# A change to a kernel

A Trainium2 kernel in raw Bass. Each change is traced through the code before it is run; then its result is given, and at the end why.

## The inputs

From the reference program:

~~~python
kernel_name = 'mk_hybrid_d4_jaxref_r8_c849c6'
~~~

The reference program's inputs, by name, type and shape:

~~~text
L0_attn_a_x: float32 [2, 1024, 128]
L0_attn_a_Wq: float32 [128, 128]
L0_attn_a_bq: float32 [128]
L0_attn_a_Wk: float32 [128, 128]
L0_attn_a_bk: float32 [128]
L0_attn_a_Wv: float32 [128, 128]
L0_attn_a_bv: float32 [128]
L0_attn_a_Wo: float32 [128, 128]
L0_attn_a_bo: float32 [128]
L0_attn_b_Wq: float32 [128, 128]
L0_attn_b_Wk: float32 [128, 32]
L0_attn_b_Wv: float32 [128, 32]
L0_attn_b_Wo: float32 [128, 128]
L0_ffn_w1: float32 [128, 512]
L0_ffn_b1: float32 [512]
L0_ffn_w2: float32 [512, 128]
L0_ffn_b2: float32 [128]
L1_attn_a_ln1_w: float32 [128]
L1_attn_a_ln1_b: float32 [128]
L1_attn_a_conv_w: float32 [128, 1, 4]
L1_attn_a_conv_b: float32 [128]
L1_attn_a_qk_w: float32 [128, 128]
L1_attn_a_v_w: float32 [128, 128]
L1_attn_a_g_w: float32 [128, 128]
L1_attn_a_g_b: float32 [128]
L1_attn_a_o_w: float32 [128, 128]
L1_attn_a_onorm_w: float32 [128]
L1_attn_a_onorm_b: float32 [128]
L1_attn_a_gamma_attn: float32 [16, 1, 1]
L1_attn_a_ln2_w: float32 [128]
L1_attn_a_ln2_b: float32 [128]
L1_attn_a_gate_w: float32 [512, 128]
L1_attn_a_up_w: float32 [512, 128]
L1_attn_a_down_w: float32 [128, 512]
L1_attn_a_gamma1: float32 [128]
L1_attn_a_gamma2: float32 [128]
L1_attn_b_Wq: float32 [128, 128]
L1_attn_b_bq: float32 [128]
L1_attn_b_Wk: float32 [128, 128]
L1_attn_b_bk: float32 [128]
L1_attn_b_Wv: float32 [128, 128]
L1_attn_b_bv: float32 [128]
L1_attn_b_Wo: float32 [128, 128]
L1_attn_b_bo: float32 [128]
L1_ffn_wqkv: float32 [2, 128, 1536]
L1_ffn_q_scale: float32 [2, 64]
L1_ffn_k_scale: float32 [2, 64]
L1_ffn_wo: float32 [2, 512, 128]
L1_ffn_ln_g: float32 [2, 128]
L1_ffn_ln_b: float32 [2, 128]
L1_ffn_w1: float32 [2, 128, 682]
L1_ffn_b1: float32 [2, 682]
L1_ffn_w2: float32 [2, 341, 128]
L1_ffn_b2: float32 [2, 128]
L2_attn_a_Wq: float32 [128, 128]
L2_attn_a_bq: float32 [128]
L2_attn_a_Wk: float32 [128, 128]
L2_attn_a_bk: float32 [128]
L2_attn_a_Wv: float32 [128, 128]
L2_attn_a_bv: float32 [128]
L2_attn_a_Wo: float32 [128, 128]
L2_attn_a_bo: float32 [128]
L2_attn_b_ln_g: float32 [128]
L2_attn_b_ln_b: float32 [128]
L2_attn_b_sq_w: float32 [128, 128]
L2_attn_b_sq_b: float32 [128]
L2_attn_b_srw_w: float32 [128, 128]
L2_attn_b_srw_b: float32 [128]
L2_attn_b_res_scale: float32 [1]
L2_attn_b_in_proj_w: float32 [128, 512]
L2_attn_b_conv_w: float32 [256, 4]
L2_attn_b_conv_b: float32 [256]
L2_attn_b_x_proj_w: float32 [256, 40]
L2_attn_b_dt_w: float32 [8, 256]
L2_attn_b_dt_b: float32 [256]
L2_attn_b_A_log: float32 [256, 16]
L2_attn_b_D: float32 [256]
L2_attn_b_out_proj_w: float32 [256, 128]
L2_ffn_W_fc: float32 [512, 128]
L2_ffn_ln_w: float32 [512]
L2_ffn_ln_b: float32 [512]
L2_ffn_W_proj: float32 [128, 512]
L3_attn_a_Wq: float32 [8, 128, 128]
L3_attn_a_bq: float32 [8, 128]
L3_attn_a_Wk: float32 [8, 128, 128]
L3_attn_a_bk: float32 [8, 128]
L3_attn_a_Wv: float32 [8, 128, 128]
L3_attn_a_bv: float32 [8, 128]
L3_attn_a_Wo: float32 [8, 128, 128]
L3_attn_a_bo: float32 [8, 128]
L3_attn_a_g1: float32 [8, 128]
L3_attn_a_be1: float32 [8, 128]
L3_attn_a_g2: float32 [8, 128]
L3_attn_a_be2: float32 [8, 128]
L3_attn_a_W1: float32 [8, 128, 512]
L3_attn_a_c1: float32 [8, 512]
L3_attn_a_W2: float32 [8, 512, 128]
L3_attn_a_c2: float32 [8, 128]
L3_attn_a_gf: float32 [128]
L3_attn_a_bef: float32 [128]
L3_attn_b_theta_log: float32 [64]
L3_attn_b_nu_log: float32 [64]
L3_attn_b_gamma_log: float32 [64]
L3_attn_b_B_re: float32 [64, 128]
L3_attn_b_B_im: float32 [64, 128]
L3_attn_b_C_re: float32 [128, 64]
L3_attn_b_C_im: float32 [128, 64]
L3_attn_b_D: float32 [128]
L3_ffn_ln1_scale: float32 [128]
L3_ffn_ln1_shift: float32 [128]
L3_ffn_wq: float32 [128, 128]
L3_ffn_wk: float32 [128, 128]
L3_ffn_wv: float32 [128, 128]
L3_ffn_wo: float32 [128, 128]
L3_ffn_bo: float32 [128]
L3_ffn_ln2_scale: float32 [128]
L3_ffn_ln2_shift: float32 [128]
L3_ffn_gate_w: float32 [128, 8]
L3_ffn_w1: float32 [8, 128, 256]
L3_ffn_w2: float32 [8, 128, 256]
L3_ffn_w3: float32 [8, 256, 128]
~~~

## The kernel

This version passes the check below. Parts that the changes do not touch are left out, as marked.

~~~python
import numpy as np
import concourse.bass as bass
from concourse import mybir
from contextlib import ExitStack
F32 = mybir.dt.float32
BF16 = mybir.dt.bfloat16
I32 = mybir.dt.int32
ACT = mybir.ActivationFunctionType
ALU = mybir.AluOpType
AX = mybir.AxisListType
PLAN = ["L0a", "L0f", "L0b", "L0f", "L1a", "L1f0", "L1f1", "L1b", "L1f0", "L1f1", "L2a", "L2f", "L2m", "L2f",
        "L3a0", "L3a1", "L3a2", "L3a3", "L3a4", "L3a5", "L3a6", "L3a7", "L3f", "L3l", "L3f"]
# ... lines 13 to 59 left out
def xpos_tables():
# ... lines 61 to 67 left out
    rows = np.arange(128) % 32
    sg = np.where(np.arange(128) % 64 < 32, -1.0, 1.0)[:, None]
    cos, sin, sc = np.cos(fr).T[rows], np.sin(fr).T[rows] * sg, scale.T[rows]
    return [a.astype(np.float32) for a in (8 * cos * sc, 8 * sin * sc, cos / sc, sin / sc)]
def rows(a):
# ... lines 73 to 89 left out
def layout(sec, i):
# ... lines 91 to 118 left out
        two = lambda v: np.concatenate([v, v])[:, None]
# ... lines 120 to 139 left out
    if sec in ("L1b", "L2a"):
        p = {"L1b": "L1_attn_b_", "L2a": "L2_attn_a_"}[sec]
        o = {"L1b": HEADS, "L2a": np.arange(128)}[sec]
        return [("wq", 128, lambda: i[p + "Wq"].T[:, o]), ("wk", 128, lambda: i[p + "Wk"].T[:, o]), ("wv", 128, lambda: i[p + "Wv"].T),
                ("wo", 128, lambda: i[p + "Wo"].T), ("bv", 128, lambda: rows(i[p + "bv"][None, :])),
# ... lines 145 to 149 left out
    if sec == "L2m":
        p = "L2_attn_b_"
        out = [("sq_w", 128, lambda: i[p + "sq_w"]), ("srw_w", 128, lambda: i[p + "srw_w"]), ("in", 512, lambda: i[p + "in_proj_w"]),
               ("xp", 80, lambda: kt(i[p + "x_proj_w"])), ("dtw", 256, lambda: rows(i[p + "dt_w"])),
# ... lines 154 to 175 left out
        two = lambda n: np.concatenate([i[p + n], i[p + n]])[:, None]
# ... lines 177 to 184 left out
    at, where = 0, {}
# ... lines 186 to 196 left out
        self.flags, self.name, self.line, self.at = flags, name, None, {}
    def up(self, key=None, by=1):
        self.line = self.flags.line_of(self.name)
        self.line[1] += by
        self.at[key] = self.newest()
        return (self.line[0], by)
    def also(self, key):
        self.at[key] = self.newest()
    def on(self, key):
        return (None, 0) if COUNTING[0] else self.at[key]
# ... lines 207 to 210 left out
class Flags:
    def __init__(self, nc, ctx):
        self.nc, self.ctx, self.all, self.lines, self.engine = nc, ctx, {}, {}, None
# ... lines 214 to 222 left out
    def restart(self):
        for line in self.lines.values():
# ... lines 225 to 232 left out
        self.e, self.seen = e, {}
    def wait_ge(self, sem, value):
        if self.seen.get(id(sem), 0) < value:
            self.seen[id(sem)] = value
            self.e.wait_ge(sem, value)
# ... lines 238 to 244 left out
def attention_order(causal):
# ... lines 246 to 252 left out
    for n, (k, qc, kti, nk) in enumerate(units):
        begin.setdefault((k, qc), 2 * n)
    lead, total = 0, 0
    for p in pairs:
        total += wide(p)
        lead = max(lead, total - rate * (begin[p[0], p[1] // 4] - 7))
    out, waiting, taken = [], [], [0]
    def put(kind, banks, *args):
        out.append((kind, taken[0]) + args)
        taken[0] += banks
    def settle(now):
        for item in sorted([x for x in waiting if x[0] <= now], key=lambda x: x[0]):
            waiting.remove(item)
            put(*item[1:])
    issued, n = 0, 0
    def maxima(until, now):
        nonlocal issued, n
        while n < len(pairs) and issued + wide(pairs[n]) / 2 <= until:
            k, i, rr, k0 = pairs[n]
            put("max", 2, *pairs[n])
            issued += wide(pairs[n])
            n += 1
            if i % 2 and rr and (n == len(pairs) or pairs[n][0:3] != (k, i, rr)):
                waiting.append((now + 4, "rows", 1, k, i))
            if now < 0:
                now += 1
                settle(now)
    maxima(lead, -1000)
    rest = [x[0] for x in waiting]
    for z, x in enumerate(list(waiting)):
        waiting[z] = (x[0] - max(rest) + 4,) + x[1:]
    for h in range(halves):
        u, p2 = divmod(h, 2)
        maxima(lead + rate * (h + 1), h)
        put("front", 0, u, p2)
        if p2 and u:
            put("back", 0, u - 1)
            k, qc, kti, nk = units[u - 1]
            if kti == nk - 1:
                waiting.append((h + 2, "finish", 1, k, qc))
                if (k, qc) == (3, 1):
                    for c in range(2):
                        waiting.append((h + 6 + 4 * c, "turn", 1, c))
                        waiting.append((h + 9 + 4 * c, "out", 1, c))
        settle(h)
    put("back", 0, len(units) - 1)
    settle(halves + 100)
    put("finish", 1, 7, 1)
    for c in (2, 3):
        put("turn", 1, c)
    for c in (2, 3):
        put("out", 1, c)
    return out
def program(nc, plan, wall, half, pad, xin, out):
    where, _ = places(plan)
    ctx = ExitStack()
    with ctx:
        def sb(name, n):
            return ctx.enter_context(nc.sbuf_tensor(name, [128, n], F32))
        SLOT = max(where[s][1] for s in plan)
        X = sb("X", 2048)
        CS = sb("CS", where["CST"][1])
        WS = [sb("WS0", SLOT), sb("WS1", SLOT)]
        AR = sb("AR", 12 * 2048 + 1024)
        H16 = ctx.enter_context(nc.sbuf_tensor("H16", [128, 1320], BF16))
# ... lines 318 to 323 stand in the diff
        PS = ctx.enter_context(nc.psum_tensor("PS", [128, 4096], F32))
        F = Flags(nc, ctx)
        x_done = [F.x0, F.x1, F.x2, F.x3]
        w_in = [F.w_in0, F.w_in1]
        swap_in = [F.swap_in0, F.swap_in1, F.swap_in2, F.swap_in3]
        qk_in = [F.qk_in0, F.qk_in1, F.qk_in2]
        free = {}
        order = {causal: attention_order(causal) for causal in (False, True)}
        units_of = {causal: attention_units(causal) for causal in (False, True)}
        def bank(k, n=512):
            return PS[:, 512 * k:512 * k + n]
        def slot(k, n=512):
            return TP[:, 512 * k:512 * k + n]
        def big(k, n=1):
            return AR[:, 2048 * k:2048 * (k + n)]
        def C(name):
            o, n = where["CST"][2][name]
            return CS[:, o:o + n]
        H = {"I": H16[:, 0:128], "LOWQ": H16[:, 128:256], "LOWK": H16[:, 256:384], "BAND": H16[:, 384:512], "BAND0": H16[:, 512:640],
             "EXP8": H16[0:48, 640:768], "EXP64": H16[0:24, 768:1280], "J8": H16[0:24, 1280:1288], "J32": H16[0:96, 1288:1320]}
        cs = lambda c: slice(512 * c, 512 * c + 512)
        ts_ = lambda t: slice(128 * t, 128 * t + 128)
        def weights(s):
            names = where[plan[s]][2]
            return lambda n: WS[s % 2][:, names[n][0]:names[n][0] + names[n][1]]
        def x_ready(s, c):
            if s < 0:
                return F.x_in.on("x")
            if plan[s] == "L1f0":
                return F.geglu_x.on((s, c))
            return x_done[c].on(s)
        def mm(e, o, *pairs):
            for n, (l, r) in enumerate(pairs):
                t = e.matmul(o, l, r, start=(n == 0), stop=(n == len(pairs) - 1))
            return t
        def stt(e, o, a, s, b, f1, f2):
            return e.scalar_tensor_tensor(out=o, in0=a, scalar=s, in1=b, op0=f1, op1=f2)
        def copy(e, o, i):
            return e.activation(o, i, ACT.Copy, scale=1.0)
        def ln_pe(e, w, k, src, ready, chunks, A, B, sq=(0, 1, 2, 3), gap=0):
            for c in chunks:
                for t in ready(c):
                    w.wait_ge(*t)
                w.wait_ge(*free[A[c]])
                for i in range(4):
                    if len(chunks) == 4:
                        t = mm(e, bank(A[c])[:, ts_(i)], (src[:, ts_(4 * c + i)], C("C")))
                    else:
                        t = e.transpose(bank(A[c])[:, ts_(i)], src[:, ts_(4 * c + i)], C("I"))
                t.then_inc(*F.ln_turned.up((k, c)))
                free[A[c]] = F.ln_normal.on((k, c))
            for _ in range(2 + gap):
                yield
            for c in chunks:
                w.wait_ge(*F.ln_normal.on((k, c)))
                w.wait_ge(*free[B[c]])
                for i in range(4):
                    t = e.transpose(bank(B[c])[:, ts_(i)], slot_of(sq[c])[:, ts_(i)], C("I"))
                t.then_inc(*F.ln_back.up((k, c)))
                free[B[c]] = F.ln_out.on((k, c))
            yield
        def tiles4(a):
            return a.rearrange("p (i n) -> p i n", i=4)
        def ln_stats(c):
            return tiles4(LNS[:, 36 * c:36 * c + 24]), tiles4(LNS[:, 36 * c + 24:36 * c + 32]), SV[:, 4 * c:4 * c + 4]
# ... lines 389 to 579 left out
        def la_slots(chunks, own):
            z = chunks[0]
            pairs = list(range(4 * z, 4 * chunks[-1] + 4, 2))
            low, high = own[0:len(own) // 2], own[len(own) // 2:]
            f, x = deal(low, pairs), deal(high, pairs)
            qe, qr = deal(low, chunks), deal(high, chunks)
            num, rows = deal(low, chunks), deal(high, chunks)
            return f, x, qe, qr, num, rows
        def la_pe(e, w, k, n, ready, W, chunks, banks, own, ones, added):
            pairs, bs, at = la_places(k, chunks, banks)
            _, _, _, _, num, rows = la_slots(chunks, own)
# ... lines 591 to 632 left out
            for c in chunks:
# ... lines 634 to 636 left out
                turned(e, bank(b), slot_of(rows[c])).then_inc(*F.la_turned.up((k, c)))
            yield
            for c in chunks:
                b = at["turn", c]
                w.wait_ge(*F.la_rows.on((k, c)))
                mm(e, bank(b), (H["EXP8"], turned_rows(slot_of(rows[c])))).then_inc(*F.la_wide.up((k, c)))
# ... lines 643 to 655 left out
        def la_act(e, w, k, W, chunks, banks, own):
            pairs, bs, at = la_places(k, chunks, banks)
            f, x, qe, qr, num, rows = la_slots(chunks, own)
# ... lines 659 to 683 left out
            for c in chunks:
                w.wait_ge(*F.la_turned.on((k, c)))
                copy(e, turned_rows(slot_of(rows[c])), bank(at["turn", c])[0:48, :]).then_inc(*F.la_rows.up((k, c)))
            for _ in range(4):
                yield
        def la_dve(e, w, k, W, chunks, banks, own, add):
            pairs, bs, at = la_places(k, chunks, banks)
            f, x, qe, qr, num, rows = la_slots(chunks, own)
# ... lines 692 to 719 left out
            for c in chunks:
# ... lines 721 to 726 left out
                stacked(e, w, v, slot_of(rows[c])).then_inc(*F.la_parts.up((k, c)))
# ... lines 728 to 895 left out
        def attention_pe(e, w, s, V, vhead, causal, wo, added):
            units = units_of[causal]
            for kind, n, *args in order[causal]:
# ... lines 899 to 919 left out
                if kind == "rows":
# ... lines 921 to 990 left out
        def attention_act(e, w, s, scale, causal):
            units = units_of[causal]
            for kind, n, *args in order[causal]:
                if kind == "rows":
                    k, i = args
                    p, pos = bank(ring(n)), slice(128 * (i - 1), 128 * (i + 1))
# ... lines 997 to 1307 left out
        def l1a_dve(e, w, s, W):
# ... lines 1309 to 1326 left out
            w.wait_ge(*F.conv_decay.on(s))
            e.tensor_scalar(rdec, dec, 1e-6, None, ALU.add).then_inc(*F.dve_step.up())
            w.wait_ge(*F.dve_step.newest())
            e.reciprocal(rdec, rdec).then_inc(*F.conv_rdecay.up(s))
            for c in ALL:
                w.wait_ge(*F.conv_norm.on((s, c)))
                e.tensor_scalar(SM[:, 64 * c:64 * c + 64], bank(c, 64), 1e-24, None, ALU.max).then_inc(*F.conv_norm_max.up((s, c)))
            rsqrt_dve(e, w, s, SM[:, 0:256], slot(0, 256), slot(1, 256))
            w.wait_ge(*F.rsqrt_root.on(s))
            for c in ALL:
                stacked(e, w, SM[:, 64 * c:64 * c + 64], slot(4 + c)).then_inc(*F.conv_parts.up((s, c)))
            first = slice(0, 1024)
            w.wait_ge(*F.conv_gate.on((s, 1)))
            w.wait_ge(*F.conv_v_copied.on((s, 1)))
            e.tensor_tensor(s1[:, first], v[:, first], g[:, first], ALU.mult).then_inc(*F.dve_step.up())
            w.wait_ge(*F.dve_step.newest())
            e.tensor_tensor(s1[:, first], s1[:, first], dec, ALU.mult).then_inc(*F.conv_decayed.up((s, 0)))
            for c in ALL:
                d = KPAD[:, c // 2, 1 + 512 * (c % 2):513 + 512 * (c % 2)]
                w.wait_ge(*F.conv_wide.on((s, c)))
                w.wait_ge(*F.conv_k.on((s, c)))
                e.tensor_tensor(d, d, bank(c), ALU.mult).then_inc(*F.conv_k_unit.up((s, c)))
            for b in range(2):
                t_ = slice(1024 * b, 1024 * b + 1024)
                w.wait_ge(*F.conv_decayed1.on(s) if b else F.conv_decayed.on((s, 0)))
                w.wait_ge(*F.conv_k_unit.on((s, 2 * b + 1)))
                e.tensor_tensor(v[:, t_], KPAD[:, b, 0:1024], W("rot"), ALU.add).then_inc(*F.dve_step.up())
                w.wait_ge(*F.dve_step.newest())
                e.tensor_tensor(s1[:, t_], s1[:, t_], v[:, t_], ALU.mult).then_inc(*F.dve_step.up())
                w.wait_ge(*F.dve_step.newest())
                e.tensor_tensor_scan(v[:, t_], C("ONE")[:, 0:1].to_broadcast([128, 1024]), s1[:, t_], 0.0, ALU.mult, ALU.add).then_inc(*F.dve_step.up())
                w.wait_ge(*F.dve_step.newest())
                w.wait_ge(*F.conv_scaled.on((s, b)))
                e.tensor_tensor(v[:, t_], v[:, t_], h[:, t_], ALU.mult).then_inc(*F.conv_mixed.up((s, b)))
            drain(ln_dve(e, w, (s, 2), ALL, LA))
            for c in ALL:
                w.wait_ge(*F.ln_out.on(((s, 2), c)))
                stt(e, x1[:, cs(c)], h[:, cs(c)], W("gamma1"), n[:, cs(c)], ALU.mult, ALU.add).then_inc(*F.conv_x1.up((s, c)))
            drain(ln_dve(e, w, (s, 3), ALL, LA))
            def add(e, w, c, p):
                stt(e, x1[:, cs(c)], p, W("gamma2"), x1[:, cs(c)], ALU.mult, ALU.add).then_inc(*F.conv_x2.up((s, c)))
            drain(glu_dve(e, w, s, None, 4, LATE, add))
        def l1a_pool(e, w, s, W):
            v, g, dec, rdec, s1, x1, h = big(6), big(7), big(8)[:, 0:1024], big(8)[:, 1024:2048], big(9), big(10), big(11)
            w.wait_ge(*x_ready(s - 1, 3))
            e.memset(HP[:, :, 0:3], 0.0)
            e.memset(KPAD[:, :, 0:1], 0.0)
            e.memset(dec[:, 0:1], 1.0).then_inc(*F.conv_zero.up(s))
            for k in (2, 3):
                if k == 2:
                    w.wait_ge(*F.conv_gate.on((s, 3)))
                    w.wait_ge(*F.conv_v_copied.on((s, 3)))
                    w.wait_ge(*F.conv_decay.on(s))
                    e.tensor_tensor(s1[:, 1024:2048], v[:, 1024:2048], g[:, 1024:2048], ALU.mult).then_inc(*F.pool_step.up())
                    w.wait_ge(*F.pool_step.newest())
                    e.tensor_tensor(s1[:, 1024:2048], s1[:, 1024:2048], dec, ALU.mult).then_inc(*F.conv_decayed1.up(s))
                    for b in range(2):
                        w.wait_ge(*F.conv_rdecay.on(s))
                        w.wait_ge(*F.conv_k_unit.on((s, 2 * b + 1)))
                        e.tensor_tensor(h[:, 1024 * b:1024 * b + 1024], rdec, KPAD[:, b, 1:1025], ALU.mult).then_inc(*F.conv_scaled.up((s, b)))
                drain(ln_pool(e, w, (s, k), ALL))
            for c in ALL:
                w.wait_ge(*F.conv_x2.on((s, c)))
                e.tensor_tensor(X[:, cs(c)], X[:, cs(c)], x1[:, cs(c)], ALU.add).then_inc(*x_done[c].up(s))
        QH = big(2, 2).rearrange("p (r z t) -> p r z t", r=4, z=2)
# ... lines 1392 to 1398 stand in the diff
        PARTS = [AR[:, 22528 + 512 * i:23040 + 512 * i] for i in range(2)]
        OB = AR[:, 23552:25600].rearrange("p (r t) -> p r t", r=4)
        RN = SM[:, 128:256]
        NM = [SM[:, 8 + 8 * i:14 + 8 * i] for i in range(8)]
        PROJ = [("q", "sq", "sqs", "tqc", "tqs", QH), ("k", "sk", "sks", "tkc", "tks", KH)]
        ITEMS = [(r, z) for z in (1, 0) for r in range(4)]
        SLOTS = range(-16, 142)
        UNITS = 128
        def ln_slot(q):
            return 16 * q + 30 if q < 7 else 134
        def gate_slot(q):
            return 16 * q + 39 if q < 6 else (133, 138)[q - 6]
        def down_slot(q):
            return gate_slot(q) + (2 if q == 6 else 1)
        def l1f_dense(slot_):
            g, n = slot_ // 16 + 1, slot_ % 16
            first, second = [], []
            if 3 <= g and slot_ - 3 in [ln_slot(q) for q in range(8)]:
                first += [("back", q, 0) for q in range(8) if ln_slot(q) + 3 == slot_]
            if g < 8:
                for j, at in enumerate((0, 1, 2, 3, 5, 6, 9, 10)):
                    if n == at:
                        first += [("a", g, j)]
                second = [("norm", g, j) for j, at in enumerate((2, 3, 4, 4, 6, 7, 10, 11)) if n == at] + second
                if n == 11:
                    first += [("turn", g, 0)]
                wide = 12 if g else 13
                if n in (wide, wide + 1):
                    first += [("wide", g, 2 * (n - wide))]
                    second += [("wide", g, 2 * (n - wide) + 1)]
                second += [("v", g, j) for j, at in enumerate((8, 11, 14, 15) if g else (8, 11, 12, 12)) if n == at]
            for q in range(8):
                if slot_ == 16 * q + 20:
                    first += [("wo", q, 0)]
                if slot_ == ln_slot(q):
                    second += [("ln", q, 0)]
                if slot_ == gate_slot(q):
                    first += [("gate", q, 0), ("up", q, 0), ("gate", q, 1)]
                    second += [("up", q, 1), ("gate", q, 2), ("up", q, 2)]
                if slot_ == down_slot(q):
                    first += [("down", q, 0)]
            return first, second
        def l1f_banks():
            items = [x for u in SLOTS for part in l1f_dense(u) for x in part if x[0] not in ("norm", "ln", "back")]
            return deal((5, 6, 7), items)
        def unit(u):
            g, n = u // 16, u % 16
            return g, n // 4, n % 4
        def shift_act(e, w, k, src, ready, c):
            w.wait_ge(*ready)
            copy(e, big(1)[0:64, cs(c)], src[0:64, cs(c)]).then_inc(*F.half_copied.up(k))
        def shift_dve(e, w, k, src, ready, c):
            h, first = big(1), 512 * c + (1 if c % 2 == 0 else 0)
            w.wait_ge(*ready)
            if c % 2 == 0:
                e.memset(h[64:128, 512 * c:512 * c + 1], 0.0)
            e.tensor_copy(h[64:128, first:512 * c + 512], src[64:128, first - 1:512 * c + 511]).then_inc(*F.half_shifted.up(k))
        def score_at(u):
            return bank(u % 2, 256).rearrange("p (g t) -> p g t", g=2)
        TURNED = bank(2, 256).rearrange("p (g t) -> p g t", g=2)
        def l1f_weights(s):
            views = [weights(s), weights(s + 1)]
            return lambda g: views[g // 4]
        def l1f_pe(e, w, s, W0):
            h, at, W = big(1), l1f_banks(), l1f_weights(s)
            shifted = lambda q: lambda c: [F.half_copied.on((s, 1, q)), F.half_shifted.on((s, 1, q))]
            norm = {q: ln_pe(e, w, (s, q), h, shifted(q), [q % 4], {q % 4: 4}, {q % 4: 4}, {q % 4: 12 + (q + 1) % 2}) for q in range(8)}
            def dense(items):
                for x in items:
                    name, g, j = x
                    c, Wg = g % 4, W(g)
                    if x in at:
                        k = at[x]
                        if name == "a" and j == 0:
                            w.wait_ge(*F.half_copied.on((s, 0, g)))
                            w.wait_ge(*F.half_shifted.on((s, 0, g)))
                        if name == "turn":
                            w.wait_ge(*F.head_parts.on((s, g)))
                        if name == "wide":
                            w.wait_ge(*F.head_rows.on((s, g)))
                        if name == "wo":
                            w.wait_ge(*F.win_o.on((s, g, 3)))
                        if name == "gate":
                            w.wait_ge(*F.ln_out.on(((s, g), c)))
                        if name == "down":
                            w.wait_ge(*F.geglu_h.on((s, g, 2)))
                        w.wait_ge(*free[k])
                    if name == "a":
                        r, z = ITEMS[j]
                        mm(e, bank(k), (Wg(PROJ[z][0])[:, ts_(r)], h[:, cs(c)])).then_inc(*F.head_mm.up((s, g, j)))
                        free[k] = F.head_cos.on((s, g, j))
                    if name == "norm":
                        r, z = ITEMS[j]
                        w.wait_ge(*F.head_squared.on((s, g, j)))
                        if j % 4 == 0:
                            w.wait_ge(*free[4])
                        for i in range(4):
                            n = 32 * z + 8 * i + 2 * r
                            t = mm(e, bank(4)[:, n:n + 2], (slot(j % 4)[:, ts_(i)], C("BLK64C")))
                        t.then_inc(*F.head_norm.up((s, g, j)))
                        free[4] = F.head_norm_max.on((s, g, z))
                    if name == "v":
                        mm(e, bank(k), (h[:, ts_(4 * c + j)], Wg("v"))).then_inc(*F.head_v.up((s, g, j)))
                        free[k] = F.head_v_copied.on((s, g, j))
                    if name == "turn":
                        turned(e, bank(k), PARTS[g % 2], 8).then_inc(*F.head_turned.up((s, g)))
                        free[k] = F.head_rows.on((s, g))
                    if name == "wide":
                        mm(e, bank(k), (H["EXP64"][:, ts_(j)], turned_rows(PARTS[g % 2], 8))).then_inc(*F.head_wide.up((s, g, j)))
                        free[k] = F.head_k.on((s, g, j))
                    if name == "wo":
                        mm(e, bank(k), *[(Wg("wo")[:, ts_(r)], OB[:, r, :]) for r in range(4)]).then_inc(*F.win_wo.up((s, g)))
                        free[k] = F.win_x1.on((s, g))
                    if name == "ln":
                        next(norm[g])
                    if name == "back":
                        drain(norm[g])
                    if name == "gate":
                        mm(e, bank(k), (Wg("w1")[:, 384 + 128 * j:512 + 128 * j], h[:, cs(c)])).then_inc(*F.geglu_gate.up((s, g, j)))
                        free[k] = F.geglu_bent.on((s, g, j))
                    if name == "up":
                        mm(e, bank(k), (Wg("w1")[:, ts_(j)], h[:, cs(c)])).then_inc(*F.geglu_up.up((s, g, j)))
                        free[k] = F.geglu_h.on((s, g, j))
                    if name == "down":
                        mm(e, bank(k), *[(Wg("w2")[:, ts_(m)], GH[m]) for m in range(3)]).then_inc(*F.geglu_down.up((s, g)))
                        free[k] = F.geglu_x.on((s + g // 4, c))
            def scores(u, g):
                c, r, i = unit(u)
                z, sv, top, P = c % 2, score_at(u), c % 2 == 0 and i == 0, slice(64 * g, 64 * g + 64)
                q, k = QH[P, r, z, ts_(i)], KH[P, r, z, :]
                if g == 0:
                    e.matmul(bank(u % 2, 256), H["I"], H["BAND0" if top else "BAND"].unsqueeze(1).to_broadcast([128, 2, 128]), start=True, stop=False)
                e.matmul(sv[0:64, g, 0:64], q[:, 0:64], k[:, 128 * i:128 * i + 64], start=False, stop=(g == 1 and top))
# ... lines 1532 to 1548 stand in the diff
                if u == 48:
                    begin(w, s + 1)
                if 0 <= u < UNITS:
                    g, r, i = unit(u)
                    if i == 0 and r == 0:
                        w.wait_ge(*F.head_k.on((s, g, 3)))
                        w.wait_ge(*F.head_sum.on((s, g, 7)))
                    if i == 0 and g % 2:
                        w.wait_ge(*F.head_tail.on((s, g)))
                    w.wait_ge(*(free[u] if u < 2 else F.win_exp.on((s, u - 2))))
                    scores(u, 0).then_inc(*F.win_score_one.up((s, u)))
                if 0 <= u - 4 < UNITS:
                    g, r, i = unit(u - 4)
                    w.wait_ge(*F.win_pt.on((s, u - 4)))
# ... lines 1563 to 1581 stand in the diff
                if 0 <= u - 2 < UNITS:
                    pw = PW[(u - 2) % 4]
                    w.wait_ge(*F.win_p.on((s, u - 2)))
                    w.wait_ge(*(F.win_pt.on((s, u - 3)) if u >= 3 else free[2]))
                    for g in range(2):
                        t = e.transpose(TURNED[:, g, :], pw[:, g, :], C("I"))
                    t.then_inc(*F.win_turned.up((s, u - 2)))
                dense(second)
            free[0], free[1] = F.win_exp.on((s, UNITS - 2)), F.win_exp.on((s, UNITS - 1))
            free[2] = F.win_pt.on((s, UNITS - 1))
        def l1f_act(e, w, s, W0):
            h, x1, at, W = big(1), big(10), l1f_banks(), l1f_weights(s)
            norm = {q: ln_act(e, w, (s, q), h, [q % 4], {q % 4: 4}, {q % 4: 4}, W(q)("lg"), W(q)("lb"), {q % 4: 12 + (q + 1) % 2}) for q in range(8)}
            for c in ALL:
                shift_act(e, w, (s, 0, c), big(0), F.ln_out.on((s, c)), c)
            for u in SLOTS:
                first, second = l1f_dense(u)
                if u == 48:
                    begin(w, s + 1)
                if 0 <= u < UNITS:
                    g, r, i = unit(u)
                    nm, pw, sv = NM[u % 8], PW[u % 4], score_at(u)
                    rq = RN[:, 64 * (g % 2) + 8 * i + 2 * r:64 * (g % 2) + 8 * i + 2 * r + 2]
                    w.wait_ge(*F.win_bias.on((s, u)))
                    if u >= 4:
                        w.wait_ge(*F.win_turned.on((s, u - 4)))
                    for z in range(2):
                        t = e.activation(pw[:, z, :], sv[:, z, :], ACT.Exp, bias=nm[:, 2 + z:3 + z], scale=rq[:, z:z + 1], accum_out=nm[:, 4 + z:5 + z])
                    t.then_inc(*F.win_exp.up((s, u)))
                if 0 <= u - 4 < UNITS and u % 4 == 3:
                    g, r, i = unit(u - 4)
                    w.wait_ge(*F.win_pv.on((s, u - 4)))
                    if r == 0 and g:
                        w.wait_ge(*F.win_wo.on((s, g - 1)))
                    copy(e, OB[:, r, :], bank(3)).then_inc(*F.win_o.up((s, g, r)))
                for x in first + second:
                    name, g, j = x
                    if name == "a":
                        if 8 * g + j >= 4:
                            w.wait_ge(*F.head_norm.on((s, g, j - 4) if j >= 4 else (s, g - 1, j + 4)))
                        w.wait_ge(*F.head_mm.on((s, g, j)))
                        if 8 * g + j >= 2:
                            w.wait_ge(*swap_in[(j - 2) % 4].on((s, g, j - 2) if j >= 2 else (s, g - 1, j + 6)))
                        copy(e, RAW[j % 2], bank(at[x])).then_inc(*F.head_raw.up((s, g, j)))
# ... lines 1626 to 1633 stand in the diff
                        copy(e, turned_rows(PARTS[g % 2], 8), bank(at[x])[0:24, :]).then_inc(*F.head_rows.up((s, g)))
                    if name == "back":
                        drain(norm[g])
                    if name == "gate":
                        w.wait_ge(*F.geglu_gate.on((s, g, j)))
                        if g:
                            w.wait_ge(*F.geglu_down.on((s, g - 1)))
                        e.activation(GH[j], bank(at[x]), ACT.Gelu, bias=W(g)("b1")[:, 3 + j:4 + j]).then_inc(*F.geglu_bent.up((s, g, j)))
                for q in range(8):
                    if u == 16 * q + 21:
                        shift_act(e, w, (s, 1, q), x1, F.win_x1.on((s, q)), q % 4)
                    if u == down_slot(q) + 1 and q < 4:
                        shift_act(e, w, (s, 0, q + 4), big(0), F.geglu_x.on((s, q)), q)
        def l1f_dve(e, w, s, W0):
            x, h, x1, at, W = big(0), big(1), big(10), l1f_banks(), l1f_weights(s)
            norm = {q: ln_dve(e, w, (s, q), [q % 4], {q % 4: 4}, {q % 4: 12 + (q + 1) % 2}) for q in range(8)}
            roots = {}
            for c in ALL:
                shift_dve(e, w, (s, 0, c), x, F.ln_out.on((s, c)), c)
            def gated(items):
                for name, g, j in items:
                    if name == "up":
                        w.wait_ge(*F.geglu_up.on((s, g, j)))
                        w.wait_ge(*F.geglu_bent.on((s, g, j)))
                        stt(e, GH[j], bank(at[name, g, j]), W(g)("b1")[:, j:j + 1], GH[j], ALU.add, ALU.mult).then_inc(*F.geglu_h.up((s, g, j)))
            for u in SLOTS:
                if u == 48:
                    begin(w, s + 1)
                if 0 <= u < UNITS:
                    g, r, i = unit(u)
                    nm, rq = NM[u % 8], RN[:, 64 * (g % 2) + 8 * i + 2 * r:64 * (g % 2) + 8 * i + 2 * r + 2]
                    w.wait_ge(*F.win_score.on((s, u)))
                    w.wait_ge(*F.head_root.on((s, g, 0)))
                    e.tensor_reduce(nm[:, 0:2], score_at(u), AX.X, ALU.max, negate=True).then_inc(*F.dve_step.up())
                    w.wait_ge(*F.dve_step.newest())
                    e.tensor_tensor(nm[:, 2:4], nm[:, 0:2], rq, ALU.mult).then_inc(*F.win_bias.up((s, u)))
                if 0 <= u - 1 < UNITS:
                    nm = NM[(u - 1) % 8]
                    w.wait_ge(*F.win_exp.on((s, u - 1)))
                    e.reciprocal(nm[:, 4:6], nm[:, 4:6]).then_inc(*F.win_recip.up((s, u - 1)))
                first, second = l1f_dense(u - 1) if u > -16 else ([], [])
                for item in first + second:
                    name, g, j = item
                    c = g % 4
                    if name == "a":
                        r, z = ITEMS[j]
                        _, scale, _, table, _, dst = PROJ[z]
                        w.wait_ge(*F.head_squared.on((s, g, j)))
                        stt(e, dst[:, r, g % 2, :], bank(at[item]), W(g)(scale), W(g)(table)[:, cs(g % 2)], ALU.mult, ALU.mult).then_inc(*F.head_cos.up((s, g, j)))
                    if name == "norm" and j in (3, 7):
                        z = ITEMS[j][1]
                        rn = RN[:, 64 * (g % 2) + 32 * z:64 * (g % 2) + 32 * z + 32]
                        w.wait_ge(*F.head_norm.on((s, g, j)))
                        e.tensor_scalar(rn, bank(4)[:, 32 * z:32 * z + 32], 1e-24, None, ALU.max).then_inc(*F.head_norm_max.up((s, g, z)))
                        w.wait_ge(*F.head_norm_max.on((s, g, z)))
                        roots[g, z] = root_steps(e, w, rn, SV[:, 64:96], SV[:, 96:128], (s, g, z))
                        next(roots[g, z])
                    if name == "wide":
                        d = KH[:, j, g % 2, :]
                        w.wait_ge(*F.head_wide.on((s, g, j)))
                        w.wait_ge(*F.head_sum.on((s, g, j)))
                        e.tensor_tensor(d, d, bank(at[item]), ALU.mult).then_inc(*F.head_k.up((s, g, j)))
                    if name == "wo":
                        w.wait_ge(*F.win_wo.on((s, g)))
                        e.tensor_tensor(x1[:, cs(c)], bank(at[item]), x[:, cs(c)], ALU.add).then_inc(*F.win_x1.up((s, g)))
                        shift_dve(e, w, (s, 1, g), x1, F.win_x1.on((s, g)), c)
                    if name == "ln":
                        next(norm[g])
                    if name == "down":
                        done = F.geglu_x
                        w.wait_ge(*F.geglu_down.on((s, g)))
                        stt(e, x[:, cs(c)], bank(at[item]), W(g)("b2"), x1[:, cs(c)], ALU.add, ALU.add).then_inc(*done.up((s + g // 4, c)))
                        if g < 4:
                            shift_dve(e, w, (s, 0, g + 4), x, done.on((s, g)), c)
                for name, g, j in l1f_dense(u - 2)[0] if u > -15 else []:
                    if name == "a":
                        _, _, scale, _, table, _ = PROJ[ITEMS[j][1]]
                        w.wait_ge(*swap_in[j % 4].on((s, g, j)))
                        stt(e, slot(4 + j % 4), slot(4 + j % 4), W(g)(scale), W(g)(table)[:, cs(g % 2)], ALU.mult, ALU.mult).then_inc(*F.head_sin.up((s, g, j)))
                first, second = l1f_dense(u)
                gated(first)
                if 0 <= u - 2 < UNITS:
                    if u >= 5:
                        w.wait_ge(*F.win_pv.on((s, u - 5)))
# ... lines 1718 to 1723 stand in the diff
                g, n = u // 16 + 1, u % 16
                if g < 8 and n in (5, 6, 7):
                    next(roots[g, 1], None)
                if g < 8 and n in (12, 13, 14):
                    next(roots[g, 0], None)
                if g < 8 and n == 8:
                    w.wait_ge(*F.head_root.on((s, g, 1)))
                    stacked(e, w, RN[:, 64 * (g % 2) + 32:64 * (g % 2) + 64], PARTS[g % 2], 8).then_inc(*F.head_parts.up((s, g)))
        def l1f_pool(e, w, s, W0):
            for u in SLOTS:
                if 0 <= u - 1 < UNITS:
                    nm, pw = NM[(u - 1) % 8], PW[(u - 1) % 4]
                    w.wait_ge(*F.win_recip.on((s, u - 1)))
                    e.tensor_tensor(pw, pw, nm[:, 4:6].unsqueeze(2).to_broadcast([128, 2, 128]), ALU.mult).then_inc(*F.win_p.up((s, u - 1)))
                first, second = l1f_dense(u - 1) if u > -16 else ([], [])
                for name, g, j in l1f_dense(u - 2)[0] if u > -15 else []:
                    if name == "a":
                        r, z = ITEMS[j]
                        d = PROJ[z][5][:, r, g % 2, :]
                        w.wait_ge(*F.head_sin.on((s, g, j)))
                        e.tensor_tensor(d, d, slot(4 + j % 4), ALU.add).then_inc(*F.head_sum.up((s, g, j)))
                for name, g, j in second:
                    if name == "ln":
                        drain(ln_pool(e, w, (s, g), [g % 4]))
                if 0 <= u < UNITS and u % 32 == 1:
                    g = u // 16
                    w.wait_ge(*F.head_k.on((s, g, 3)))
# ... lines 1751 to 1758 stand in the diff
                        w.wait_ge(*F.geglu_x.on((s + 1, c)))
                        e.tensor_tensor(X[:, cs(c)], X[:, cs(c)], big(0)[:, cs(c)], ALU.add).then_inc(*x_done[c].up(s + 1))
        def l1f_sp(e, w, s):
            for g in range(8):
                if g == 7:
                    for c in ALL:
                        w.wait_ge(*F.geglu_x.on((s, c)))
                    load(e, s + 2)
                for j in range(8):
                    done, into = swap_in[j % 4], slot(4 + j % 4)
                    w.wait_ge(*F.head_raw.on((s, g, j)))
                    if 8 * g + j >= 4:
                        w.wait_ge(*F.head_sum.on((s, g, j - 4) if j >= 4 else (s, g - 1, j + 4)))
                    for p in range(4):
                        e.dma_start(into[32 * p:32 * p + 32, :], RAW[j % 2][32 * (p ^ 1):32 * (p ^ 1) + 32, :]).then_inc(*done.up((s, g, j), 16))
        PROB = [AR[:, 4 * 2048 + 1024 * i:4 * 2048 + 1024 * i + 1024] for i in range(3)]
        PROBT = [AR[:, 6 * 2048 + 1024 * i:6 * 2048 + 1024 * i + 1024] for i in range(2)]
        VL = big(3).rearrange("p (t n) -> p t n", n=128)
        ROWS = [(b, i) for b in range(2) for i in range(8)]
        def l2a_pe(e, w, s, W):
            n, q, kk = big(0), big(1), big(2)
            for side, wn in enumerate(("wq", "wk")):
                for c in ALL:
                    k = 4 * (1 - side) + c
                    w.wait_ge(*F.ln_out.on((s, c)))
                    w.wait_ge(*free[k])
                    mm(e, bank(k), (W(wn), n[:, cs(c)])).then_inc(*F.one_qk.up((s, side, c)))
                    free[k] = F.one_qk_copied.on((s, side, c))
            for i in range(16):
                k = LATE[i % 8]
                w.wait_ge(*free[k])
                mm(e, bank(k, 128), (n[:, ts_(i)], W("wv")), (C("ONE")[0:1, :], W("bv")[0:1, :])).then_inc(*F.one_v.up((s, i)))
                free[k] = F.one_v_copied.on((s, i))
            w.wait_ge(*F.one_v_copied.on((s, 15)))
            for u in range(len(ROWS) + 2):
                if u < len(ROWS):
                    b, i = ROWS[u]
                    ks, wide = 2 * (u % 2), 128 * (i + 1)
                    sc = PS[:, 512 * ks:512 * ks + 1024]
                    l = q[:, ts_(8 * b + i)]
                    w.wait_ge(*free[ks])
                    w.wait_ge(*free[ks + 1])
                    for z in range(0, wide, 512):
                        m = min(512, wide - z)
                        e.matmul(sc[:, z:z + m], l, kk[:, 1024 * b + z:1024 * b + z + m], start=True, stop=(z + m < wide))
                    e.matmul(sc[:, wide - 128:wide], H["I"], H["LOWQ"], start=False, stop=True).then_inc(*F.one_score.up((s, u)))
                    free[ks] = free[ks + 1] = F.one_exp.on((s, u))
                if 1 <= u <= len(ROWS):
                    b, i = ROWS[u - 1]
                    w.wait_ge(*F.one_p.on((s, u - 1)))
                    w.wait_ge(*free[4])
                    w.wait_ge(*free[5])
                    for z in range(i + 1):
                        t = e.transpose(PS[:, 2048 + 128 * z:2176 + 128 * z], PROB[(u - 1) % 3][:, ts_(z)], C("I"))
                    t.then_inc(*F.one_turned.up((s, u - 1)))
                    free[4] = free[5] = F.one_pt.on((s, u - 1))
                if u >= 2:
                    b, i = ROWS[u - 2]
                    k = 6 + u % 2
                    w.wait_ge(*F.one_pt.on((s, u - 2)))
                    w.wait_ge(*free[k])
                    mm(e, bank(k, 128), *[(VL[:, 8 * b + z, :], PROBT[u % 2][:, ts_(z)]) for z in range(i + 1)]).then_inc(*F.one_pv.up((s, u - 2)))
                    free[k] = F.one_out.on((s, u - 2))
            out_pe(e, w, s, n, lambda c: F.one_out.on((s, 4 * c + 3)), W("wo"), LA, x_added(s))
# ... lines 1823 to 2148 left out
        def l2m_dve(e, w, s, W):
# ... lines 2150 to 2187 left out
            for k, (b, d, j) in enumerate(STEPS):
                t_, db, hs = slice(1024 * b, 1024 * b + 1024), DB[k % 4], HS[k % 2]
# ... lines 2190 to 2210 left out
        def l2m_pool(e, w, s, W):
# ... lines 2212 to 2214 left out
            def du(b, d):
                half = slice(1024 * b, 1024 * b + 1024)
# ... lines 2217 to 2486 left out
        def l3l_dve(e, w, s, W):
# ... lines 2488 to 2529 left out
            for b in range(2):
                t_ = slice(1024 * b, 1024 * b + 1024)
# ... lines 2532 to 2687 left out
~~~

## The check

Each version is built for the chip and then run in the instruction-level simulator with its race detector on. The run must end, and the outputs must be finite and agree with the reference within bounds. A version can fail by a data race, a semaphore race, a deadlock, NaN or inf, wrong values, a read of memory that it has not written, or a refusal by the build. The simulator fills memory that was never written with NaN and refuses most reads of bytes that still belong to an earlier tile.

## Change 1, to the kernel above

~~~diff
--- before.py
+++ after.py
@@ -318,6 +318,7 @@
         TP = sb("TP", 8 * 512)
         SM = sb("SM", 384)
         RAW = [sb("RAW0", 512)[:, :], sb("RAW1", 512)[:, :]]
+        VXT = sb("VXT", 2048)
         LNS = sb("LNS", 144)
         MBT = ctx.enter_context(nc.sbuf_tensor("MBT", [128, 1024], BF16))
         SV = sb("SV", 6 * 64)
@@ -1392,7 +1393,7 @@
         KH = big(4, 2).rearrange("p (r z t) -> p r z t", r=4, z=2)
         VH = big(6, 2).rearrange("p (t n) -> p t n", t=8)
         KB = big(8)[:, 0:256].rearrange("p (r t) -> p r t", r=4)
-        VB = big(8)[:, 256:768]
+        VX = VXT[:, :].rearrange("p (t n) -> p t n", t=4)
         GH = [AR[:, 17152 + 512 * m:17664 + 512 * m] for m in range(3)]
         PW = [AR[:, 18688 + 256 * i:18944 + 256 * i].rearrange("p (g t) -> p g t", g=2) for i in range(4)]
         PTR = [AR[:, 19712 + 256 * i:19968 + 256 * i].rearrange("p (g t) -> p g t", g=2) for i in range(3)]
@@ -1532,17 +1533,13 @@
                 if not top:
                     e.matmul(sv[0:64, g, 64:128], q[:, 0:64], k[:, 128 * i - 64:128 * i] if i else KB[P, r, :], start=False, stop=(g == 1))
                 return e.matmul(sv[64:128, g, :], q[:, 64:128], k[:, ts_(i)], start=False, stop=(g == 1))
-            def values(u, part):
+            def values(u):
                 c, r, i = unit(u)
-                tb, tile = PTR[u % 3], 4 * (c % 2) + i
+                tb, tile, rows = PTR[u % 3], 4 * (c % 2) + i, slice(0, 64 if c % 2 == 0 and i == 0 else 128)
                 for g in range(2):
                     d, o = slice(128 * r + 64 * g, 128 * r + 64 * g + 64), bank(3)[64 * g:64 * g + 64, ts_(i)]
-                    if part == "low":
-                        t = e.matmul(o[:, 0:64], VH[0:64, tile, d], tb[0:64, g, 0:64], start=True, stop=(tile == 0))
-                    if part == "odd":
-                        t = e.matmul(o[:, 64:128], VH[:, tile, d], tb[:, g, 64:128], start=True, stop=True)
-                    if part == "up":
-                        t = e.matmul(o[:, 0:64], VH[64:128, tile - 1, d] if i else VB[64:128, d], tb[64:128, g, 0:64], start=False, stop=True)
+                    e.matmul(o[:, 64:128], VH[:, tile, d], tb[:, g, 64:128], start=True, stop=True)
+                    t = e.matmul(o[:, 0:64], VX[rows, i, d], tb[rows, g, 0:64], start=True, stop=True)
                 return t
             for u in SLOTS:
                 first, second = l1f_dense(u)
@@ -1563,19 +1560,13 @@
                     if i == 0:
                         w.wait_ge(*F.head_v_copied.on((s, g, 3)))
                         w.wait_ge(*free[3])
-                    values(u - 4, "odd")
-                    if u > 4:
-                        w.wait_ge(*F.win_pv.on((s, u - 5)))
-                    t = values(u - 4, "low")
-                    t.then_inc(*(F.win_low if i or g % 2 else F.win_pv).up((s, u - 4)))
+                    w.wait_ge(*F.win_vx.on((s, g, i)))
+                    values(u - 4).then_inc(*F.win_pv.up((s, u - 4)))
                 if 0 <= u < UNITS:
                     w.wait_ge(*F.win_score_one.on((s, u)))
                     scores(u, 1).then_inc(*F.win_score.up((s, u)))
                 if 0 <= u - 4 < UNITS:
                     g, r, i = unit(u - 4)
-                    if i or g % 2:
-                        w.wait_ge(*F.win_low.on((s, u - 4)))
-                        values(u - 4, "up").then_inc(*F.win_pv.up((s, u - 4)))
                     if i == 3:
                         free[3] = F.win_o.on((s, g, r))
                 dense(first)
@@ -1626,8 +1617,8 @@
                         e.activation(slot(j % 4), bank(at[x]), ACT.Square).then_inc(*F.head_squared.up((s, g, j)))
                     if name == "v":
                         w.wait_ge(*F.head_v.on((s, g, j)))
-                        if g >= 2 and g % 2 == 0 and j == 3:
-                            w.wait_ge(*F.head_tail.on((s, g - 1)))
+                        if g >= 2 and j == 3:
+                            w.wait_ge(*F.win_vx.on((s, g - 1, 0)))
                         copy(e, VH[:, 4 * (g % 2) + j, :], bank(at[x])).then_inc(*F.head_v_copied.up((s, g, j)))
                     if name == "turn":
                         w.wait_ge(*F.head_turned.on((s, g)))
@@ -1718,6 +1709,15 @@
                     w.wait_ge(*F.win_turned.on((s, u - 2)))
                     e.tensor_copy(PTR[(u - 2) % 3], TURNED).then_inc(*F.win_pt.up((s, u - 2)))
                 gated(second)
+                if 0 <= u < UNITS and 1 <= u % 16 <= 4:
+                    g, i = u // 16, u % 16 - 1
+                    w.wait_ge(*F.head_v_copied.on((s, g, 3)))
+                    if g:
+                        w.wait_ge(*F.win_pv.on((s, 16 * g - 4 + i)))
+                    t = e.tensor_copy(VX[0:64, i, :], VH[0:64, 4 * (g % 2) + i, :])
+                    if i or g % 2:
+                        t = e.tensor_copy(VX[64:128, i, :], VH[64:128, 4 * (g % 2) + i - 1, :])
+                    t.then_inc(*F.win_vx.up((s, g, i)))
                 for q in range(8):
                     if u == ln_slot(q) + 2:
                         drain(norm[q])
@@ -1751,8 +1751,7 @@
                     w.wait_ge(*F.head_v_copied.on((s, g, 3)))
                     if g:
                         w.wait_ge(*F.win_pv.on((s, 16 * g - 4)))
-                    e.tensor_copy(KB, KH[:, :, 0, 448:512])
-                    e.tensor_copy(VB, VH[:, 3, :]).then_inc(*F.head_tail.up((s, g + 1)))
+                    e.tensor_copy(KB, KH[:, :, 0, 448:512]).then_inc(*F.head_tail.up((s, g + 1)))
                 for q in range(4, 8):
                     if u == down_slot(q) + 2 or (q == 7 and u == SLOTS[-1]):
                         c = q % 4
~~~

### Trace

1. Hunks in order.
 - `VXT = sb("VXT", 2048)`: new SBUF tensor, 8192 bytes per partition.
 - `VB` (a view in `big(8)`) goes; `VX` views `VXT` as [128, 4, 512].
 - `values(u)`: the "low", "odd" and "up" parts become two matmuls per `g` into bank 3, reading `VH`, `VX` and `PTR`.
 - `l1f_pe` loop: the waits on `win_pv(u-5)` and `win_low` go, a wait on `win_vx` comes, and `win_pv` rides on `values`.
 - `l1f_act`, "v": the `head_tail` wait for even `g` becomes `win_vx.on((s, g - 1, 0))` for every g >= 2 at j = 3.
 - `l1f_dve`: new copies `VH` -> `VX`, incrementing `win_vx`.
 - `l1f_pool`: the `VB` copy goes; `head_tail` now rides on the `KB` copy.

2. Space. Printed tensors: X 8192, AR 102400, H16 2640, TP 16384, SM 1536, RAW 4096, VXT 8192, LNS 576, MBT 2048, SV 1536, in all 147600 bytes. The Trainium skill's SBUF page gives about 208 KiB usable, leaving about 65,200 bytes for `CS` and two `SLOT`s. `layout` is mostly left out. The L1f0 names printed need q 512, k 512, v 512, wo 512, four tables of at least 1024, w1 768, w2 384: at least 7296 floats, so two slots take at least 58368 bytes. About 7000 bytes are then left for `CS` and the small vectors. The total cannot be formed, so this stays open as a risk.

3. Is the arithmetic the same? `scores` puts current keys 0..63 of the tile in columns 0:64 for queries 0:64, and the previous 64 keys in columns 64:128. After the transpose, `tb[0:64, g, 0:64]` holds current keys and `tb[64:128, g, 0:64]` previous keys. DVE fills `VX[0:64, i]` from `VH[0:64, 4*(g%2)+i]` and `VX[64:128, i]` from `VH[64:128, 4*(g%2)+i-1]`. For g = 1, i = 0 that is tile 3, which `VB` used to hold. For g = 0, i = 2 it is tile 2 below and tile 1 above. The single K = 128 product equals low plus up.

4. Unwritten bytes? For even g, i = 0, `if i or g % 2` skips the upper copy. There `rows` is `slice(0, 64)`, so the matmul reads only rows 0:64 of both operands. Every other (g, i) reads 128 rows after both copies. Closed by `slice(0, 64 if c % 2 == 0 and i == 0 else 128)`.

5. Is `VX` complete when PE reads it? `t.then_inc(*F.win_vx.up((s, g, i)))` sits on the second copy only. Both run on DVE; the skill's PSUM page calls that queue strict FIFO, and the VectorE page says the next op starts only when the pipe empties or, unheld, somewhat earlier. Here the second copy's input and output start at quadrant 2 after accesses at quadrant 0, so it is held until the first has finished. When only one copy is issued, it carries the increment. PE then waits with `F.win_vx.on((s, g, i))` before `values(u - 4)`.

6. Is the source ready? Copies for group g run at DVE slots 16g+1 to 16g+4 after `head_v_copied.on((s, g, 3))`. ACT writes j = 0..3 in order, so the fourth increment covers all four tiles, and tile 3 of group g-1 is older.

7. Can `VX[:, i]` be overwritten while still read? Its last reader in group g-1 is r = 3, unit 16(g-1)+12+i = 16g-4+i, exactly the wait. For g = 1, i = 0 that is unit 12; for g = 7, i = 3 it is unit 111. `win_pv` rides on the last matmul of the unit, and matmuls complete in program order. In the second L1f pass g = 0 has no `win_pv` wait, but `head_v_copied(s,0,3)` follows a PE matmul issued after every earlier `values`.

8. Can ACT overwrite `VH` under the new DVE reads? Group g writes tiles 4*(g%2)+j. Readers from group g-2: PE waited for all four of their `win_vx` before its `values`, at latest slot 16(g-1)+3, and issues `head_v` for g from slot 16(g-1)+8; ACT waits for `head_v`. The one later reader is group g-1 odd, i = 0, tile 3. For g = 2, j = 3, ACT waits on `win_vx(1, 0)`, incremented after that copy. Closed by the changed wait.

9. Deadlock? DVE slot 16g+1+i needs `win_pv(16g-4+i)`, issued at PE slot 16g+i. That PE slot needs `win_pt(16g+i-4)` from DVE slot 16g+i-2 and group g-1's `win_vx`, finished long before. PE first needs `win_vx(g, i)` at slot 16g+i+4, three slots after DVE makes it. ACT's `win_vx(g-1, 0)` wait is at slot 16(g-1)+15 against DVE slot 16(g-1)+1. `head_v_copied(g,3)` comes at ACT slot 16g-1 (slot -4 for g = 0). The last copy is slot 116, for units from 115 on. No cycle.

10. Waits lost with "low" and "up". Those were K = 64 matmuls in row tiles 0 and 64 into bank 3, which the skill's PSUM page says collide unless synchronised. Does a pair of different row tiles remain? The only K = 64 product now is rows 0:64 for even g, i = 0; every other bank-3 product spans all 128 rows. No matmul on rows 64:128 alone writes bank 3. Scores use banks 0 and 1 and keep `win_score_one`. At u = 4 the order is odd g0 (128 rows), low g0 (64 rows), odd g1, low g1; the two `g` use different column halves, partitions 0:64 and 64:128. A K = 128 product shares row group 0 with the K = 64 one, so they are not disjoint row tiles.

11. Bits: each matmul has start and stop true, and nothing accumulates across. The second start clears bits over the quadrants, not the data of columns 64:128. ACT reads bank 3 after `win_pv` of i = 3, and the next r waits `free[3]`, set after `values`.

12. `PTR` reuse still waits `win_pv(u-5)`. `KB` keeps its waits, and `head_tail` rides on the copy PE needs. `win_pv` and `win_vx` each have one incrementing engine. `VB` and `win_low` have no other printed use. The DVE rebinding of `g` precedes `g, n = u // 16 + 1, u % 16`. The copies are same-partition fp32 with one input, legal.

13. Weighing. No race, cycle or wrong index was found. The riskiest new access is the odd-group copy of tile 3, closed by `F.win_vx.on((s, g - 1, 0))` in ACT. The remaining doubt is space, which the printed lines cannot settle, then the bank 3 mix of 64- and 128-row products. A pass is forecast.

Verdict before the run: it passes the check (chance of passing: 77 in 100).

### Result

The version passed the check. It also gave the right result on a Trainium2 chip.

## Why change 1 passed

A near version failed with a data race:

~~~text
RaceCondition: Serialization hazard (Pool instruction with Q7 core 4 reading SBUF partitions 64-79 then Pool instruction with Q7 core 0 reading SBUF partitions 64-79): the earlier instruction is Pool instruction #239 and engine Pool is only synchronized with Pool instructions through #234 when the current instruction issues; two Q7 cores both reading, or both writing, the same 16 SBUF partitions at the same time can corrupt data and hang the Pool engine (seen on trn2 hardware). Make the Pool engine wait for the earlier instruction's completion before it issues the current one.
Earlier instruction:
[cut]
~~~

From that version to this one:

~~~diff
--- before.py
+++ after.py
@@ -1710,4 +1710,13 @@
                     e.tensor_copy(PTR[(u - 2) % 3], TURNED).then_inc(*F.win_pt.up((s, u - 2)))
                 gated(second)
+                if 0 <= u < UNITS and 1 <= u % 16 <= 4:
+                    g, i = u // 16, u % 16 - 1
+                    w.wait_ge(*F.head_v_copied.on((s, g, 3)))
+                    if g:
+                        w.wait_ge(*F.win_pv.on((s, 16 * g - 4 + i)))
+                    t = e.tensor_copy(VX[0:64, i, :], VH[0:64, 4 * (g % 2) + i, :])
+                    if i or g % 2:
+                        t = e.tensor_copy(VX[64:128, i, :], VH[64:128, 4 * (g % 2) + i - 1, :])
+                    t.then_inc(*F.win_vx.up((s, g, i)))
                 for q in range(8):
                     if u == ln_slot(q) + 2:
@@ -1737,13 +1746,4 @@
                     if name == "ln":
                         drain(ln_pool(e, w, (s, g), [g % 4]))
-                if 0 <= u < UNITS and 1 <= u % 16 <= 4:
-                    g, i = u // 16, u % 16 - 1
-                    w.wait_ge(*F.head_v_copied.on((s, g, 3)))
-                    if g:
-                        w.wait_ge(*F.win_pv.on((s, 16 * g - 4 + i)))
-                    t = e.tensor_copy(VX[0:64, i, :], VH[0:64, 4 * (g % 2) + i, :])
-                    if i or g % 2:
-                        t = e.tensor_copy(VX[64:128, i, :], VH[64:128, 4 * (g % 2) + i - 1, :])
-                    t.then_inc(*F.win_vx.up((s, g, i)))
                 if 0 <= u < UNITS and u % 32 == 1:
                     g = u // 16
~~~

The place that could most easily have broken is the refill of `VX`. Its upper copy, `VX[64:128, i, :]` from `VH[64:128, ...]`, starts at partition 64. In this version the copies stand in `l1f_dve`.

The near version issued the same lines in `l1f_pool`. There an operand starting at 64 gives its partitions 64-79 to Q7 core 0. An instruction starting at 0 over 128 partitions gives them to core 4. The message names that pair: core 4 reading 64-79, then core 0, with Pool synchronized only through #234 while the earlier instruction is #239. The later one starts at partition 64, and the upper copy is the only printed Pool instruction of that version that does. The earlier is likely a full-height Pool instruction such as the `pw` multiply; the message is cut. The deciding rule, that two Q7 cores must not both read the same 16 partitions unsynchronized, comes from the message.

Moving the copies to VectorE removes the overlap. The VectorE page's held model makes the upper copy wait, because its start quadrant differs from the lower copy's, so `t.then_inc(*F.win_vx.up((s, g, i)))` on the last copy covers both. PE waits on `win_vx`, and the wait on `win_pv(16g-4+i)` guards reuse. The `KB` copy left on Pool covers all partitions from 0.

The trace in hindsight. The forecast was right. Steps 5 to 8 decided it: both copies run on VectorE, one increment covers them, and `head_v_copied`, `win_pv` and `win_vx` order the source, the reuse and the overwrite of `VH`. The trace never noted that the choice of engine matters for an operand starting at partition 64; step 12 only called the copies legal. Step 2 left space open because `CS` and the slots rest on left-out lines; the build settles that it fits. The doubt that step 13 kept over 64-row and 128-row products in bank 3, which step 10 had argued are not disjoint row tiles, did not show in the simulator or in the right result on the chip.

To carry over. When a copy of a partition half starting at 64 is added, check which engine issues it: on Pool, a neighbouring instruction starting at partition 0 and reaching past 64 assigns the same partitions to another Q7 core, so a completion wait is needed between them.
